# A change to a kernel

A Trainium2 kernel in Tile for eight cores. Each change is traced through the code before it is run; then its result is given, and at the end why.

## The inputs

From the reference program:

~~~python
kernel_name = 'mk_prb_d1_jaxref_r4_40b166'
_drawn_inputs = setup_float32
def setup_float32(seed: int=0):
    np.random.seed(seed)
    _w = jnp.asarray
    def _L0_attn_setup():
        import jax, jax.numpy as jnp
        import numpy as np
        import math
        FACTOR = 1
        key = jax.random.key(0)
        x = jax.random.normal(key, (8, 128, 1024), dtype=jnp.float32)
        return {'x': x}
    _L0_attn_in = _L0_attn_setup()
    def _L0_ffn_setup():
        import jax, jax.numpy as jnp
        import numpy as np
        _TRIPLES = [(1, 2, 3), (1, 4, 5), (1, 7, 6), (2, 4, 6), (2, 5, 7), (3, 4, 7), (3, 6, 5)]
        def _oct_struct():
            S = np.zeros((8, 8, 8), np.float32)
            S[0, 0, 0] = 1.0
            for i in range(1, 8):
                S[0, i, i] = 1.0
                S[i, 0, i] = 1.0
                S[i, i, 0] = -1.0
            for a, b, c in _TRIPLES:
                for x, y, z in ((a, b, c), (b, c, a), (c, a, b)):
                    S[x, y, z] = 1.0
                    S[y, x, z] = -1.0
            return jnp.asarray(S)
        S_OCT = _oct_struct()
        N_EMBD = 1024
        HIDDEN = 2732
        def ternary_dequant(W):
            scale = jnp.mean(jnp.abs(W))
            Wq = scale * jnp.clip(jnp.round(W / scale), -1.0, 1.0)
            return W + jax.lax.stop_gradient(Wq - W)
        def oct_ternary_linear(xp, W):
            Wq = ternary_dequant(W)
            M = jnp.einsum('jik,jod->koid', S_OCT, Wq)
            return jnp.einsum('...id,koid->...ko', xp, M)
        key = jax.random.key(0)
        k1, k2, k3, k4 = jax.random.split(key, 4)
        B, T = (2, 512)
        d8, h8 = (N_EMBD // 8, HIDDEN // 8)
        std_in = 1.0 / np.sqrt(N_EMBD)
        std_h = 1.0 / np.sqrt(HIDDEN)
        return {'x': jax.random.normal(k1, (B, T, N_EMBD), jnp.float32), 'w_gate': jax.random.normal(k2, (8, h8, d8), jnp.float32) * std_in, 'w_up': jax.random.normal(k3, (8, h8, d8), jnp.float32) * std_in, 'w_down': jax.random.normal(k4, (8, d8, h8), jnp.float32) * std_h}
    _L0_ffn_in = _L0_ffn_setup()
    _d = {'L0_attn_x': _L0_attn_in['x'], 'L0_ffn_w_gate': _L0_ffn_in['w_gate'], 'L0_ffn_w_up': _L0_ffn_in['w_up'], 'L0_ffn_w_down': _L0_ffn_in['w_down']}
    _x0 = _d['L0_attn_x']
    _d['L0_attn_x'] = jax.random.normal(jax.random.fold_in(jax.random.key(0), 1), (1, 2048, 1024), dtype=_x0.dtype)
    del _x0
    return _d
def setup_float32(seed=0):
    import zlib
    import numpy as np
    out = dict(_drawn_inputs(seed))
    spreads = {}
    factors = {}
    for name, (base, spread) in spreads.items():
        noise = np.random.default_rng([zlib.crc32(name.encode()), seed]).standard_normal(out[name].shape)
        drawn = base * np.exp(spread * noise) if base else spread * noise
        out[name] = jnp.asarray(drawn.astype(out[name].dtype))
    for name, factor in factors.items():
        out[name] = (out[name] * factor).astype(out[name].dtype)
    return out
def setup_inputs():
    return {k: jnp.asarray(v).astype(jnp.bfloat16) for k, v in setup_float32(0).items()}
~~~

## The kernel

This version passes the check below.

~~~python
import itertools
from contextlib import ExitStack
import numpy as np
import ml_dtypes
from concourse import mybir, bass
from concourse.masks import make_identity
from concourse.libnrt import PhysicalAddress, get_dma_mask_from_physical
from concourse.kernels.custom_comms.subchip_allgather import logical_to_physical_core_id
A = mybir.AluOpType
F = mybir.ActivationFunctionType
BF = mybir.dt.bfloat16
F32 = mybir.dt.float32
U32 = mybir.dt.uint32
L = 1024
H8 = 341
CH = ((0, 128), (128, 128), (256, 85))
NW = 8 * H8 * 128
WARM = (9, 3)
def input_shard_spec():
    eight = ("core_a", "core_b", "hbm")
    return {
        "L0_attn_x": (None, eight, None),
        "L0_ffn_w_gate": (eight, None, None),
        "L0_ffn_w_up": (eight, None, None),
        "L0_ffn_w_down": (None, eight, None),
    }
def _oct_signs():
    sg = np.zeros((8, 8), int)
    sg[0, 0] = 1
    for i in range(1, 8):
        sg[0, i] = sg[i, 0] = 1
        sg[i, i] = -1
    for a, b, c in ((1, 2, 3), (1, 4, 5), (1, 7, 6), (2, 4, 6), (2, 5, 7), (3, 4, 7), (3, 6, 5)):
        for x, y in ((a, b), (b, c), (c, a)):
            sg[x, y] = 1
            sg[y, x] = -1
    return sg
SG = _oct_signs()
def _chi(c, i):
    return -1 if bin(c & i).count("1") & 1 else 1
def _blocks(xv, wv, av):
    flip = lambda v, i: -1 if v and i == 3 else 1
    found = {}
    for A, B, a, e in itertools.product(range(2), range(2), range(4), range(4)):
        bad = []
        for k, i in itertools.product(range(4), range(4)):
            sg = SG[(4 * A + k) ^ (4 * B + i), 4 * B + i]
            if sg != _chi(e, k) * flip(av[A], k) * _chi(a, i) * flip(xv[A, B], i) * flip(wv[A, B], k ^ i):
                bad.append((k, i, sg))
        if len(bad) == 4:
            found.setdefault((A, B), (a, e, bad))
    assert len(found) == 4, sorted(found)
    return found
AB = [(A, B) for A in range(2) for B in range(2)]
GXV, GWV, GAV = {(A, B): 1 - (A ^ B) for A, B in AB}, {k: 1 for k in AB}, (0, 0)
GBLK = _blocks(GXV, GWV, GAV)
DXV, DWV, DAV = {(A, B): 1 - B for A, B in AB}, {(A, B): 1 - A for A, B in AB}, (0, 1)
DBLK = _blocks(DXV, DWV, DAV)
def _tables():
    n = np.arange(512)[:, None] - 511.5
    k = np.arange(1, 513)[None, :]
    ca = np.cos(2 * np.pi * k * n / L)
    cb = np.sin(2 * np.pi * k * n / L)
    kk = np.arange(1, 513)[:, None]
    t = np.arange(1, 513)[None, :]
    ck = np.where(kk == 512, 1.0, 2.0) / L
    cc = -ck * (1.0 - np.cos(2 * np.pi * ((kk * t) % L) / L))
    b = lambda m: np.ascontiguousarray(m.reshape(4, 128, 512).transpose(1, 0, 2)).astype(ml_dtypes.bfloat16)
    return b(ca), b(cb), b(cc)
def kernel(tc, ins, outs):
    nc = tc.nc
    V, S, G, P = nc.vector, nc.scalar, nc.gpsimd, nc.tensor
    x = ins["L0_attn_x"]
    out = outs[0]
    ta, tb, tcc = _tables()
    ta, tb, tcc = (nc.inline_tensor(m, name=nm) for m, nm in ((ta, "dct"), (tb, "dst"), (tcc, "corr")))
    GROUP = [list(range(8))]
    PIECES = [(0, 0, 512), (0, 512, 1024), (1, 0, 256), (1, 256, 512), (1, 512, 768), (1, 768, 1024)]
    with (
        tc.sbuf_pool(name="sb", bufs=1) as pool,
        tc.sbuf_pool(name="wk", bufs=2) as wk,
        tc.psum_pool(name="ps", bufs=1) as ps,
        tc.tile_pool(name="dr", bufs=1, space=bass.MemoryType.DRAM) as dpool,
        ExitStack() as ctx,
    ):
        def bank(i, shape, dtype=F32):
            return ps.tile(shape, dtype, name=f"bank{i}", tag=f"bank{i}")
        def behind(a, b, sync=True):
            a, b = (getattr(i, "ins", i) for i in (a, b))
            cls = mybir.DependencyClass.Sync if sync else mybir.DependencyClass.NoSync
            tc.add_manual_dep(a, b.name, mybir.DependencyInfo(cls, mybir.DependencyReason.DATA), reason="leaves the DMA engines or the engine to the exchange")
        sums = pool.tile([128, 8, 8], F32, name="sums")
        WR = [pool.tile([128, 8, 2 * sz], BF, name=f"wr{c}") for c, (_, sz) in enumerate(CH)]
        DR = pool.tile([128, 8, 4 * 384], BF, name="DR")
        every = [pool.tile([128, 7, c1 - c0], BF, name=f"every{i}") for i, (_, c0, c1) in enumerate(PIECES)]
        cc = ctx.enter_context(tc.collective(replica_groups=GROUP, shared_outs=[sums[:], *[w[:] for w in WR], DR[:], *[e[:] for e in every]], sems=5 + len(PIECES)))
        ident = pool.tile([128, 128], BF, name="ident")
        make_identity(nc, ident[:])
        negated = pool.tile([128, 128], BF, name="negated")
        G.tensor_scalar(negated[:], ident[:], -1.0, None, A.mult)
        ones = pool.tile([128, 128], F32, name="ones")
        V.memset(ones[:], 1.0)
        pre = pool.tile([128, 1], F32, name="pre")
        mhalf = pool.tile([128, 1], F32, name="mhalf")
        G.memset(mhalf[:], -0.5)
        minus = pool.tile([128, 2], F32, name="minus")
        G.memset(minus[:], -1.0)
        rb = pool.tile([128, 2], F32, name="rb")
        G.iota(rb[:], [[128 * 2048, 2]], base=0, channel_multiplier=2048, allow_small_or_imprecise_dtypes=True)
        euler = pool.tile([128, 2, 3], F32, name="euler")
        G.memset(euler[:], float(np.e))
        m192 = pool.tile([128, 1], F32, name="m192")
        V.memset(m192[:], -192.0)
        warm = pool.tile([128, 512], BF, name="warm")
        V.memset(warm[:], 0.0)
        asum = pool.tile([128, 8], F32, name="asum")
        V.memset(asum[:], 0.0)
        SD = pool.tile([128, 4, 3, 8, 16], BF, name="SD")
        tern = pool.tile([128, 3, 2, 4, 16], BF, name="tern")
        half = pool.tile([128, 3, 2, 4, 16], BF, name="half")
        V.memset(SD[64:128, 0:4:3, 2], 0.0)
        V.memset(tern[64:128, 2], 0.0)
        rawm = pool.tile([128, 2, 2, 128], BF, name="rawm")
        rawt = pool.tile([128, 2, 128], BF, name="rawt")
        rawd = pool.tile([128, H8], BF, name="rawd")
        wg, wu = (ins["L0_ffn_" + nm] for nm in ("w_gate", "w_up"))
        main = lambda w: w[0, 0:256, :].rearrange("(c p) d -> p c d", p=128)
        xs = pool.tile([128, 2, 1024], BF, name="xs")
        for t in range(2):
            nc.sync.dma_start(out=xs[:, t], in_=x[0, t * 128:(t + 1) * 128, :])
        nc.scalar.dma_start(out=rawm[:, 1], in_=main(wu))
        nc.scalar.dma_start(out=rawm[:, 0], in_=main(wg))
        nc.sync.dma_start(out=rawd[:], in_=ins["L0_ffn_w_down"].rearrange("j o d -> (j o) d"))
        for m, w in enumerate((wg, wu)):
            nc.sync.dma_start(out=rawt[:85, m], in_=w[0, 256:H8, :])
        CA = pool.tile([128, 4, 512], BF, name="CA", tag="tCA")
        CB = pool.tile([128, 4, 512], BF, name="CB", tag="tCB")
        CC = pool.tile([128, 4, 512], BF, name="CC")
        nc.sync.dma_start(out=CA[:], in_=ta[:])
        late = [nc.sync.dma_start(out=m[:], in_=tm[:]) for m, tm in ((CB, tb), (CC, tcc))]
        tot = pool.tile([128, 4], F32, name="tot")
        scale = pool.tile([128, 4], F32, name="scale")
        inv = pool.tile([128, 3], F32, name="inv")
        sud = pool.tile([128, 1], F32, name="sud")
        sud2 = pool.tile([128, 2], F32, name="sud2")
        SW = [pool.tile([128, 2, sz], BF, name=f"sw{c}") for c, (_, sz) in enumerate(CH)]
        st = pool.tile([128, 2, 2, 6], F32, name="st")
        mv = pool.tile([128, 2, 2], F32, name="mv")
        ve = pool.tile([128, 2], F32, name="ve")
        rstd = pool.tile([128, 2], F32, name="rstd")
        xn = pool.tile([128, 2, 1024], BF, name="xn")
        xx = dpool.tile([256, 2, 1024], BF, name="xx")
        early = pool.tile([128, 3, 2048], BF, name="early", tag="early")
        fold = early[:, 0].rearrange("p (e t f) -> p e t f", e=2, t=2)
        fT = early[:, 1].rearrange("p (e c f) -> p e c f", e=2, c=4)
        xu = early[:, 2].rearrange("p (h i f) -> p h i f", h=2, i=4)
        X2 = pool.tile([128, 2, 8, 256], BF, name="X2")
        XH = pool.tile([128, 2, 8, 256], BF, name="XH")
        AX = mybir.AxisListType
        E = mybir.EngineType
        def quantise(aps, eng):
            for ap, m in aps:
                eng.tensor_scalar(ap, ap, inv[:ap.shape[0], m:m + 1], 192.0, A.mult, A.add)
            for ap, m in aps:
                eng.tensor_scalar(ap, ap, 191.0, 193.0, A.max, A.min)
        def spread(c):
            sz = CH[c][1]
            b = sb[:, c]
            for m in range(2):
                P.transpose(b[:, m, :sz], rawm[:, m, c] if c < 2 else rawt[:sz, m], ident[:sz, :sz])
            return S.activation(SW[c][:], b[:, :, :sz], F.Identity, bias=m192[:])
        def send(c):
            inc = cc.remote_dma_broadcast_einops(WR[c][:], SW[c][:].rearrange("p m o -> p (m o)"), remote_sem=cc.sems[1 + c], repeat="R p f -> S p R f")
            cc.wait_inc(cc.sems[1 + c], inc, acquire=[WR[c][:]])
        def xh(A_, eng):
            for B in range(2):
                v = GXV[A_, B]
                for z in range(2):
                    op = eng.tensor_tensor(XH[:, v, 4 * B + z:4 * B + 4:2], xu[:, B, 0::2], xu[:, B, 3::-2] if v else xu[:, B, 1::2], A.subtract if z else A.add)
            return op
        WH = [pool.tile([128, 8, 2 * sz], BF, name=f"wh{c}") for c, (_, sz) in enumerate(CH)]
        wu_ = {}
        def hadamard(c, eng, level, zs=(0, 1)):
            f = 2 * CH[c][1]
            if level == 0 and zs[0] == 0:
                wu_[c] = pool.tile([128, 2, 4, f], BF, name=f"wu{c}", tag=("wu0", "tCA", "tCB")[c])
            u = wu_[c]
            w = WR[c][:].rearrange("p (h j) f -> p h j f", h=2)
            o = WH[c][:].rearrange("p (h j) f -> p h j f", h=2)
            for z in zs:
                if level == 0:
                    op = eng.tensor_tensor(u[:, :, 2 * z:2 * z + 2], w[:, :, 0:2], w[:, :, 2:4], A.subtract if z else A.add)
                else:
                    op = eng.tensor_tensor(o[:, :, z::2], u[:, :, 0::2], u[:, :, 3::-2], A.subtract if z else A.add)
            return op
        hT = pool.tile([128, 8, 3, 256], BF, name="hT")
        HH = pool.tile([128, 8, 3, 256], BF, name="HH", tag="early")
        STEPS = [(ch, A_, 0, 256) for ch in range(2) for A_ in range(2)] + [(2, A_, t0, 128) for t0 in (0, 128) for A_ in range(2)]
        KBANK = [(2, 3, 0, 2), (3, 0, 2, 3), (0, 2, 3, 0), (1, 2, 3, 0)] + [(0, 1)] * 4
        CBANK = [(5, 6, 7, 4)] * 4 + [(5, 6), (7, 4), (5, 6), (4, 1)]
        SHORT = 2 * CH[2][1]
        HALVED = (4, 5, 6)
        gk, gv, had, sil, up, hu = ({} for _ in range(6))
        small = []
        def tick():
            for f in small.pop(0) if small else ():
                f()
        def corrections(n):
            ch, A_, t0, w = STEPS[n]
            sz, g = CH[ch][1], 512 // w
            banks = iter(CBANK[n])
            if ch == 2:
                for q in range(2):
                    b = had[n, q] = bank(next(banks), [128, 2, SHORT])
                    bad = [(kc - 2 * q, 4 * B + ic, (4 * A_ + kc) ^ (4 * B + ic), sg) for B in range(2) for kc, ic, sg in GBLK[A_, B][2] if kc // 2 == q]
                    for i, (z, xc, j, sg) in enumerate(bad):
                        P.matmul(b[:, z], lhsT=X2[:, 0 if sg > 0 else 1, xc, t0:t0 + w], rhs=WR[ch][:, j], start=i == 0, stop=False, skip_group_check=True)
                return
            for m in range(2):
                for q in range(4 // g):
                    b = had[n, m, q] = bank(next(banks), [128, g, w])
                    i = 0
                    for z in range(g):
                        for B in range(2):
                            for kc, ic, sg in GBLK[A_, B][2]:
                                if kc == g * q + z:
                                    j = (4 * A_ + kc) ^ (4 * B + ic)
                                    P.matmul(b[:sz, z], lhsT=WR[ch][:, j, m * sz:(m + 1) * sz], rhs=X2[:, 0 if sg > 0 else 1, 4 * B + ic, t0:t0 + w], start=i == 0, stop=False, skip_group_check=True)
                                    i += 1
        def scratch(name, shape, w, **kw):
            t = wk.tile([128, int(np.prod(shape)) * 256], BF, name=name, **kw)[:, :int(np.prod(shape)) * w]
            return t.rearrange("p (m c t) -> p m c t", m=shape[0], c=4) if len(shape) == 2 else t.rearrange("p (c t) -> p c t", c=4)
        def short(name, f=SHORT, **kw):
            return wk.tile([128, 8 * 256], BF, name=name, **kw)[:, :4 * f].rearrange("p (c f) -> p c f", c=4)
        def products(n, ms=(0, 1)):
            ch, A_, t0, w = STEPS[n]
            sz, g = CH[ch][1], 512 // w
            if ch == 2:
                if ms[0] == 0:
                    gk[n] = short("gk")
                for q in ms:
                    b = bank(KBANK[n][q], [128, 2, SHORT])
                    for z in range(2):
                        c = 2 * q + z
                        for B in range(2):
                            a, e, _ = GBLK[A_, B]
                            P.matmul(b[:, z], lhsT=XH[:, GXV[A_, B], 4 * B + (c ^ e ^ a), t0:t0 + w], rhs=WH[ch][:, 4 * (A_ ^ B) + (c ^ e)], start=B == 0, stop=B == 1)
                    S.mul(gk[n][:, 2 * q:2 * q + 2], b[:], 0.125)
                return
            if ms[0] == 0:
                gk[n] = scratch("gk", (2, 4), w)
            for m in ms:
                for q in range(4 // g):
                    b = bank(KBANK[n][m * (4 // g) + q], [128, g, w])
                    for z in range(g):
                        c = g * q + z
                        for B in range(2):
                            a, e, _ = GBLK[A_, B]
                            P.matmul(b[:sz, z], lhsT=WH[ch][:, 4 * (A_ ^ B) + (c ^ e), m * sz:(m + 1) * sz], rhs=XH[:, GXV[A_, B], 4 * B + (c ^ e ^ a), t0:t0 + w], start=B == 0, stop=B == 1)
                    S.mul(gk[n][:sz, m, g * q:g * q + g], b[:sz], 0.125)
        def combine(n, parts=(slice(0, 2),)):
            ch, A_, t0, w = STEPS[n]
            sz = CH[ch][1]
            if ch == 2:
                gv[n] = short("gv")
                gu = short("gu", bufs=1) if n not in HALVED else gv[n]
                for z in range(2):
                    V.tensor_tensor(gu[:, 2 * z:2 * z + 2], gk[n][:, 0:2], gk[n][:, 2:4], A.subtract if z else A.add)
                yield
                if n in HALVED:
                    return
                for z in range(2):
                    V.tensor_tensor(gv[n][:, z::2], gu[:, 0::2], gu[:, 1::2], A.subtract if z else A.add)
                yield
                return
            gu = scratch("gu", (2, 4), w, bufs=1)
            gv[n] = scratch("gv", (2, 4), w)
            for ms in parts:
                for z in range(2):
                    tick()
                    V.tensor_tensor(gu[:sz, ms, 2 * z:2 * z + 2], gk[n][:sz, ms, 0:2], gk[n][:sz, ms, 2:4], A.subtract if z else A.add)
                yield
                for z in range(2):
                    tick()
                    V.tensor_tensor(gv[n][:sz, ms, z::2], gu[:sz, ms, 0::2], gu[:sz, ms, 1::2], A.subtract if z else A.add)
                yield
        def inject(n, ms=(0, 1)):
            ch, A_, t0, w = STEPS[n]
            sz, g = CH[ch][1], 512 // w
            if ch == 2:
                sil[n], up[n] = (wk.tile([128, 4 * 256], BF, name=nm)[:, :4 * sz].rearrange("p (c f) -> p c f", c=4) for nm in ("sil", "up"))
                for q in ms:
                    b = had[n, q]
                    ks = slice(2 * q, 2 * q + 2)
                    if n in HALVED:
                        P.matmul(b[:], lhsT=ident[:], rhs=gv[n][:, 2 * q].unsqueeze(1).to_broadcast([128, 2, SHORT]), start=False, stop=False, skip_group_check=True)
                        for z in range(2):
                            P.matmul(b[:, z], lhsT=(ident, negated)[z][:], rhs=gv[n][:, 2 * q + 1], start=False, stop=True, skip_group_check=True)
                    else:
                        P.matmul(b[:], lhsT=ident[:], rhs=gv[n][:, ks], start=False, stop=True, skip_group_check=True)
                    S.activation(sil[n][:, ks], b[:, :, :sz], F.Silu, scale=scale[:, 0:1])
                    S.copy(up[n][:, ks], b[:, :, sz:])
                return
            if ms[0] == 0:
                sil[n] = scratch("sil", (4,), w)
                up[n] = scratch("up", (4,), w)
            for m in ms:
                for q in range(4 // g):
                    b = had[n, m, q]
                    ks = slice(g * q, g * q + g)
                    P.matmul(b[:sz], lhsT=ident[:sz, :sz], rhs=gv[n][:sz, m, ks], start=False, stop=True, skip_group_check=True)
                    if m == 0:
                        S.activation(sil[n][:sz, ks], b[:sz], F.Silu, scale=scale[:sz, 0:1])
                    else:
                        S.copy(up[n][:sz, ks], b[:sz])
        hrow = {}
        def upright(t0, i):
            sz = CH[2][1]
            b = bank(i, [128, 8, 128], BF)
            for k in range(8):
                P.transpose(b[:sz, k], hrow[t0][:, k], ident[:])
            for h in range(2):
                S.copy(hT[:sz, 4 * h:4 * h + 4, 2, t0:t0 + 128], b[:sz, 4 * h:4 * h + 4])
            def chain():
                u = wk.tile([128, 4 * 256], BF, name="hu", bufs=3)[:, :].rearrange("p (h c t) -> p h c t", h=2, c=4)[:sz]
                ht = hT[:sz, :, 2, t0:t0 + 128].rearrange("p (h c) t -> p h c t", h=2)
                for z in range(2):
                    V.tensor_tensor(u[:, :, 2 * z:2 * z + 2], ht[:, :, 0:2], ht[:, :, 2:4], A.subtract if z else A.add)
                yield
                for h in range(2):
                    for z in range(2):
                        V.tensor_tensor(HH[:sz, 4 * h + z:4 * h + 4:2, 2, t0:t0 + 128], u[:, h, 0::2], u[:, h, 3::-2] if DXV[0, h] else u[:, h, 1::2], A.subtract if z else A.add)
                yield
            return chain()
        def multiply(n):
            ch, A_, t0, w = STEPS[n]
            sz, g = CH[ch][1], 512 // w
            if ch == 2:
                if A_ == 0:
                    hrow[t0] = pool.tile([128, 8, sz], BF, name=f"hrow{t0}", tag="tCB" if t0 else "tCA")
                V.tensor_tensor(hrow[t0][:, 4 * A_:4 * A_ + 4], sil[n], up[n], A.mult)
                yield
                return
            ht = hT[:sz, 4 * A_:4 * A_ + 4, ch, t0:t0 + w]
            for q in range(4 // g):
                ks = slice(g * q, g * q + g)
                tick()
                V.tensor_tensor(ht[:, ks], sil[n][:sz, ks], up[n][:sz, ks], A.mult)
            yield
            hu[n] = scratch("hu", (4,), w, bufs=3)
            for z in range(2):
                tick()
                V.tensor_tensor(hu[n][:sz, 2 * z:2 * z + 2], ht[:, 0:2], ht[:, 2:4], A.subtract if z else A.add)
            yield
        def hidden(n):
            ch, A_, t0, w = STEPS[n]
            sz = CH[ch][1]
            for z in range(2):
                V.tensor_tensor(HH[:sz, 4 * A_ + z:4 * A_ + 4:2, ch, t0:t0 + w], hu[n][:sz, 0::2], hu[n][:sz, 3::-2] if DXV[0, A_] else hu[n][:sz, 1::2], A.subtract if z else A.add)
            yield
        def weave(*chains):
            chains = [itertools.chain(*c) if isinstance(c, tuple) else c for c in chains]
            while chains:
                chains = [c for c in chains if next(c, c) is not c]
        order = ctx.enter_context(ExitStack())
        order.enter_context(tc.manual_schedule(engines={E.DVE, E.Activation, E.Pool, E.PE}))
        S.activation(pre[:], ones[:, 0:1], F.Silu)
        wb = bank(3, [128, 512])
        def idle(n):
            for _ in range(n):
                P.matmul(wb[:], lhsT=warm[:, :128], rhs=warm[:], start=True, stop=True)
        idle(WARM[0])
        junk = pool.tile([128, 256], BF, name="junk")
        for t in range(2):
            for h in range(2):
                V.bn_stats(st[:, t, h], xs[:, t, h * 512:(h + 1) * 512])
            V.bn_aggr(mv[:, t], st[:, t])
            G.tensor_scalar(ve[:, t:t + 1], mv[:, t, 1:2], 1e-5, None, A.add)
            G.tensor_tensor(rstd[:, t:t + 1], ve[:, t:t + 1], mhalf[:], A.pow)
        for m in range(2):
            S.activation(junk[:].rearrange("p (c d) -> p c d", c=2), rawm[:, m], F.Abs, accum_out=asum[:, 2 * m:2 * m + 1])
        for m in range(2):
            last = S.activation(junk[:85, 0:128], rawt[:85, m], F.Abs, accum_out=asum[:85, 2 * m + 1:2 * m + 2])
        for d in late:
            behind(d, last)
        V.tensor_reduce(asum[:, 4:5], rawd[:], AX.X, A.add, apply_absolute_value=True)
        inc = cc.remote_dma_broadcast_einops(sums[:], asum[:], remote_sem=cc.sems[0], repeat="R p f -> S p R f")
        cc.wait_inc(cc.sems[0], inc, acquire=[sums[:]])
        fb = [bank(4 + e, [128, 4, 256], BF) for e in range(2)]
        xb = [bank(6 + h, [128, 4, 256], BF) for h in range(2)]
        tk = [slice(t * 128, (t + 1) * 128) for t in range(2)]
        def norm(t):
            V.tensor_scalar(xn[:, t], xs[:, t], mv[:, t, 0:1], rstd[:, t:t + 1], A.subtract, A.mult)
        def foldup(t, e):
            (G if e else V).tensor_tensor(fold[:, e, t], xn[:, t, 0:512], xn[:, t, 1023:511:-1], A.subtract if e else A.add)
        def rows(t):
            for c in range(8):
                P.transpose(xb[c // 4][:, c % 4, tk[t]], xn[:, t, c * 128:(c + 1) * 128], ident[:])
        def folds(t, e):
            for c in range(4):
                P.transpose(fb[e][:, c, tk[t]], fold[:, e, t, c * 128:(c + 1) * 128], ident[:])
        norm(0)
        rows(0)
        norm(1)
        rows(1)
        for e in range(2):
            for t in range(2):
                foldup(t, e)
        for t in range(2):
            folds(t, 0)
        b = bank(0, [128, 64])
        P.matmul(b[:], lhsT=ones[:], rhs=sums[:].rearrange("p r c -> p (r c)"), start=True, stop=True)
        for t in range(2):
            folds(t, 1)
        for e in range(2):
            for c2 in range(2):
                S.copy(fT[:, e, 2 * c2:2 * c2 + 2], fb[e][:, 2 * c2:2 * c2 + 2])
        double = lambda q: V.tensor_scalar(X2[:, 0, 4 * q:4 * q + 4], xb[q][:], 2.0, None, A.mult)
        double(0)
        V.tensor_reduce(tot[:], b[:].rearrange("p (r c z) -> p c r z", c=4, z=2), AX.XY, A.add)
        V.tensor_scalar(scale[:], tot[:], 1.0 / NW, None, A.mult)
        V.reciprocal(inv[:], scale[:, 0:3])
        quantise([(rawm[:, m], m) for m in range(2)], V)
        db = [bank(kc, [128, 2, 256]) for kc in range(4)]
        def dft(e, c2, kc):
            for c in (2 * c2, 2 * c2 + 1):
                P.matmul(db[kc][:, e], lhsT=(CA, CB)[e][:, c, kc * 128:(kc + 1) * 128], rhs=fT[:, e, c], start=e == 0 and c == 0, stop=c == 3, skip_group_check=True)
        for kc in range(4):
            dft(0, 0, kc)
        sb = bank(4, [128, 3, 2, 128], BF)
        spread(0)
        for kc in range(4):
            dft(0, 1, kc)
        spread(1)
        send(0)
        quantise([(rawt[:85, m], m) for m in range(2)], G)
        send(1)
        G.tensor_tensor(sud[:], scale[:, 1:2], scale[:, 2:3], A.mult)
        G.tensor_scalar(sud2[:, 0:1], sud[:], 2.0, None, A.mult)
        G.tensor_scalar(sud2[:, 1:2], sud[:], 0.25, None, A.mult)
        double(1)
        xv_ = X2[:, 0].rearrange("p (h i) t -> p h i t", h=2)
        for z in range(2):
            V.tensor_tensor(xu[:, :, 2 * z:2 * z + 2], xv_[:, :, 0:2], xv_[:, :, 2:4], A.subtract if z else A.add)
        xh(0, V)
        quantise([(rawd[:], 2)], V)
        PT = pool.tile([128, 4, 256], BF, name="PT")
        for q in range(2):
            S.mul(X2[:, 1, 4 * q:4 * q + 4], xb[q][:], -2.0)
        for kc in range(4):
            for c2 in range(2):
                dft(1, c2, kc)
        spread(2)
        send(2)
        xh(1, G)
        hadamard(0, V, 0)
        for kc in range(4):
            sq = wk.tile([128, 2, 256], BF, name="sq")
            S.activation(sq[:], db[kc][:], F.Square)
            V.tensor_tensor(PT[:, kc], sq[:, 0], sq[:, 1], A.add)
        h0 = hadamard(0, V, 1)
        for t in range(2):
            behind(nc.sync.dma_start(out=xx[t * 128:(t + 1) * 128], in_=xn[:, t].unsqueeze(1).to_broadcast([128, 2, 1024])), h0)
        corrections(0)
        b = bank(3, [128, 3, 128], BF)
        for c, (d0, sz) in enumerate(CH):
            P.transpose(b[:sz, c], rawd[:, d0:d0 + sz], ident[:])
        for cs, sz in ((slice(0, 2), 128), (slice(2, 3), 85)):
            S.activation(tern[:sz, cs].rearrange("p c h j o -> p c (h j o)"), b[:sz, cs], F.Identity, bias=m192[:sz])
            S.mul(SD[:sz, 0, cs].rearrange("p c j o -> p c (j o)"), tern[:sz, cs].rearrange("p c h j o -> p c (h j o)"), sud2[:sz, 0:1])
        nm = pool.tile([128, 2], F32, name="nm")
        v8 = pool.tile([128, 2, 8], F32, name="v8")
        i8 = pool.tile([128, 2, 8], U32, name="i8")
        cb = [bank(t, [128, 512]) for t in range(2)]
        for t in range(2):
            for kc in range(4):
                P.matmul(cb[t][:], lhsT=PT[:, kc, tk[t]], rhs=CC[:, kc], start=kc == 0, stop=kc == 3)
        def largest(t):
            V.max(v8[:, t], cb[t][:])
            V.max_index(i8[:, t], v8[:, t], cb[t][:])
        largest(0)
        hadamard(1, G, 0, (0,))
        hadamard(1, V, 0, (1,))
        products(0)
        apart = (slice(0, 1), slice(1, 2))
        weave(combine(0, apart))
        for cs, sz in ((slice(0, 2), 128), (slice(2, 3), 85)):
            V.tensor_scalar(SD[:sz, 3, cs].rearrange("p c j o -> p c (j o)"), SD[:sz, 0, cs].rearrange("p c j o -> p c (j o)"), -1.0, None, A.mult)
        ch_ = lambda ap: ap.rearrange("p c h j o -> p (c h) (j o)")
        for z in range(2):
            V.tensor_tensor(ch_(half[:, :, :, 2 * z:2 * z + 2]), ch_(tern[:, :, :, 0:2]), ch_(tern[:, :, :, 2:4]), A.subtract if z else A.add)
        for wv in range(2):
            for z in range(2):
                dst = SD[:, 1 + wv].rearrange("p c (h j) o -> p (c h) j o", h=2)[:, :, z::2]
                hv = half[:].rearrange("p c h j o -> p (c h) j o")
                V.tensor_tensor(dst, hv[:, :, 0::2], hv[:, :, 3::-2] if wv else hv[:, :, 1::2], A.subtract if z else A.add)
        products(1)
        weave(combine(1))
        inject(0)
        largest(1)
        hadamard(1, G, 1)
        inc = cc.remote_dma_broadcast_einops(DR[:], SD[:].rearrange("p v c j o -> p (v c j o)"), remote_sem=cc.sems[4], repeat="R p f -> S p R f")
        cc.wait_inc(cc.sems[4], inc, acquire=[DR[:]])
        wt = pool.tile([128, 2, 4], F32, name="wt")
        hadamard(2, G, 0)
        hadamard(2, G, 1)
        G.memset(wt[:, :, 0], 1.0)
        G.tensor_tensor(wt[:, :, 1:4], euler[:], v8[:, :, 0:3], A.pow)
        DV = DR[:].rearrange("p r (v c j o) -> p v c j r o", v=4, c=3, j=8)
        def step(n, parts=(slice(0, 2),)):
            for m in range(2):
                products(n + 1, (m,))
                inject(n, (m,))
            weave(combine(n + 1, parts))
        tf = pool.tile([128, 2, 3], F32, name="tf")
        msk = pool.tile([128, 2, 3], F32, name="msk")
        n12 = pool.tile([128, 2, 1], F32, name="n12")
        off = pool.tile([128, 2, 2, 3], U32, name="off")
        mir = pool.tile([128, 2, 3], F32, name="mir")
        ws = pool.tile([128, 2], F32, name="ws")
        bc = pool.tile([128, 2, 2], F32, name="bc")
        offset = lambda t, z: V.tensor_scalar(off[:, t, z], (mir if z else tf)[:, t], rb[:, t:t + 1], None, A.add)
        small += [
            [lambda: V.tensor_scalar(tf[:], i8[:, :, 0:3], 1.0, None, A.add)],
            [lambda: V.tensor_scalar(msk[:], tf[:], 512.0, None, A.not_equal), lambda: V.tensor_scalar(mir[:], tf[:], -2.0, 1024.0, A.mult, A.add)],
            [lambda: V.tensor_tensor(n12[:], msk[:, :, 0:1], msk[:, :, 1:2], A.mult), lambda: offset(0, 0)],
            [lambda: V.tensor_scalar(msk[:, :, 2:3], n12[:], -1.0, 1.0, A.mult, A.add), lambda: offset(1, 0)],
            [lambda: V.tensor_tensor(mir[:], mir[:], msk[:], A.mult)],
            [lambda: V.tensor_tensor(mir[:], mir[:], tf[:], A.add)],
            [lambda: offset(0, 1), lambda: offset(1, 1)],
        ]
        weave(multiply(0))
        corrections(1)
        step(1, apart)
        while small:
            tick()
        gat = pool.tile([128, 2, 3, 1024], BF, name="gat")
        xflat = xx[:].flatten().unsqueeze(1)
        def gather(t, z):
            for s in range(3):
                G.indirect_dma_start(out=gat[:, t, s], out_offset=None, in_=xflat, in_offset=bass.IndirectOffsetOnAxis(ap=off[:, t, z, s:s + 1], axis=0),
                                     **(dict(compute_op=A.add) if z else {}))
        gather(0, 0)
        gather(1, 0)
        weight = lambda t: G.tensor_scalar(wt[:, t], wt[:, t], ws[:, t:t + 1], None, A.mult)
        G.tensor_scalar(msk[:], msk[:], 0.5, 0.5, A.mult, A.add)
        G.tensor_scalar(nm[:], mv[:, :, 0], -1.0, None, A.mult)
        G.tensor_tensor(wt[:, :, 1:4], wt[:, :, 1:4], msk[:], A.mult)
        G.tensor_tensor(ws[:], wt[:, :, 1], wt[:, :, 2], A.add)
        G.tensor_tensor(ws[:], ws[:], wt[:, :, 3], A.add)
        G.tensor_scalar(ws[:], ws[:], 2.0, 1.0, A.mult, A.add)
        G.tensor_tensor(ws[:], ws[:], minus[:], A.pow)
        weight(0)
        weight(1)
        G.tensor_tensor(bc[:, 0], wt[:, :, 0], rstd[:], A.mult)
        G.tensor_tensor(bc[:, 1], bc[:, 0], nm[:], A.mult)
        G.tensor_scalar(bc[:, 0], bc[:, 0], 1.0, None, A.add)
        weave(multiply(1))
        corrections(2)
        gather(0, 1)
        gather(1, 1)
        step(2, apart)
        dg = pool.tile([128, 2, 3, 128], BF, name="dg")
        base = xn
        def diagonals(t, eng):
            for k in range(3):
                if eng is S:
                    S.mul(dg[:, t, k], ident[:], wt[:, t, 1 + k:2 + k])
                else:
                    eng.tensor_scalar(dg[:, t, k], ident[:], wt[:, t, 1 + k:2 + k], None, A.mult)
        def own(t):
            G.tensor_scalar(base[:, t], xs[:, t], bc[:, 0, t:t + 1], bc[:, 1, t:t + 1], A.mult, A.add)
        ot = xs
        kb, pb, vs = {}, {}, {}
        joined = set()
        def down(t, A_, chs, i=None):
            if chs[0] == 0:
                kb[t, A_] = bank(i, [128, 4, 128])
            b = kb[t, A_]
            for ch in chs:
                sz = CH[ch][1]
                for c in range(4):
                    for B in range(2):
                        a, e, _ = DBLK[A_, B]
                        P.matmul(b[:, c], lhsT=HH[:sz, 4 * B + (c ^ e ^ a), ch, tk[t]], rhs=DV[:sz, 1 + DWV[A_, B], ch, 4 * (A_ ^ B) + (c ^ e)],
                                 start=ch == 0 and c == 0 and B == 0, stop=ch == 2, skip_group_check=True)
        def spreadout(t, A_, own_too=True):
            kk = wk.tile([128, 4, 128], BF, name="kk")
            S.activation(kk[:], kb[t, A_][:], F.Copy, scale=sud2[:, 1:2])
            u = wk.tile([128, 4, 128], BF, name="u")
            v = vs[t, A_] = wk.tile([128, 4, 128], BF, name="v")
            def chain():
                for z in range(2):
                    V.tensor_tensor(u[:, 2 * z:2 * z + 2], kk[:, 0:2], kk[:, 2:4], A.subtract if z else A.add)
                yield
                V.tensor_tensor(v[:, 0::2], u[:, 0::2], u[:, 1::2], A.add)
                if DAV[A_]:
                    V.tensor_tensor(v[:, 1], u[:, 0], u[:, 1], A.subtract)
                    V.tensor_tensor(v[:, 3], u[:, 3], u[:, 2], A.subtract)
                else:
                    V.tensor_tensor(v[:, 1::2], u[:, 0::2], u[:, 1::2], A.subtract)
                yield
                if own_too:
                    V.tensor_tensor(v[:].rearrange("p k o -> p (k o)"), v[:].rearrange("p k o -> p (k o)"), base[:, t, 512 * A_:512 * A_ + 512], A.add)
                    yield
            return chain()
        def piece(i, chs, at=None):
            t, c0, c1 = PIECES[i]
            A_ = c0 // 512
            if chs[0] == 0:
                pb[i] = bank(at, [128, (c1 - c0) // 128, 128])
            b = pb[i]
            n = 0
            for ch in chs:
                sz = CH[ch][1]
                if ch == 2:
                    for k in range(3):
                        P.matmul(b[:], lhsT=dg[:, t, k], rhs=gat[:, t, k, c0:c1], start=False, stop=False, skip_group_check=True)
                for k8 in range(c0 // 128, c1 // 128):
                    for B in range(2):
                        for kc, ic, sg in DBLK[A_, B][2]:
                            if kc == k8 - 4 * A_:
                                P.matmul(b[:, k8 - c0 // 128], lhsT=hT[:sz, 4 * B + ic, ch, tk[t]], rhs=DV[:sz, 0 if sg > 0 else 3, ch, k8 ^ (4 * B + ic)],
                                         start=ch == 0 and n == 0, stop=ch == 2, skip_group_check=True)
                                n += 1
        def finish(i):
            t, c0, c1 = PIECES[i]
            A_ = c0 // 512
            o = ot[:, t, c0:c1].rearrange("p (k o) -> p k o", o=128)
            V.tensor_tensor(o, o if i in joined else pb[i][:], vs[t, A_][:, c0 // 128 - 4 * A_:c1 // 128 - 4 * A_], A.add)
            yield
        def join(i):
            t, c0, c1 = PIECES[i]
            joined.add(i)
            V.tensor_tensor(ot[:, t, c0:c1], pb[i][:].rearrange("p k o -> p (k o)"), base[:, t, c0:c1], A.add)
            yield
        own(0)
        diagonals(1, G)
        own(1)
        weave(multiply(2))
        corrections(3)
        step(3)
        diagonals(0, S)
        weave(hidden(0))
        weave(multiply(3))
        corrections(4)
        piece(0, (0,), 3)
        products(5)
        weave(combine(5))
        weave(hidden(1))
        corrections(5)
        inject(4)
        weave(multiply(4))
        products(6)
        weave(combine(6))
        weave(hidden(2))
        inject(5)
        weave(multiply(5))
        weave(hidden(3))
        piece(0, (1,))
        corrections(6)
        down(0, 0, (0,), 2)
        chain = upright(0, 4)
        weave(chain)
        products(7)
        weave(combine(7))
        down(0, 0, (1,))
        piece(0, (2,))
        inject(6)
        down(0, 0, (2,))
        weave(multiply(6))
        weave(spreadout(0, 0))
        weave(finish(0))
        corrections(7)
        down(0, 1, (0, 1), 7)
        inject(7)
        down(0, 1, (2,))
        weave(multiply(7))
        weave(spreadout(0, 1))
        piece(1, (0, 1, 2), 0)
        chain = upright(128, 5)
        weave(chain, finish(1))
        down(1, 0, (0, 1), 3)
        piece(2, (0, 1, 2), 6)
        down(1, 1, (0, 1), 2)
        down(1, 0, (2,))
        first = spreadout(1, 0, False)
        weave((first, finish(2)), join(2))
        down(1, 1, (2,))
        first = spreadout(1, 1)
        piece(3, (0, 1, 2), 7)
        weave(first, (join(3), finish(3)))
        for i in (4, 5):
            piece(i, (0, 1, 2), (5, 0)[i - 4])
            weave(finish(i))
        order.close()
        orow = out[0].rearrange("(r t p) d -> p r t d", t=2, p=128)
        stores = "out"
        def store(q, ap, src):
            ins_ = q.dma_start(out=ap, in_=src)
            ins_ = getattr(ins_, "ins", ins_)
            tc.declare_no_dep(ins_, group=stores, reason="the stores write disjoint parts of the output")
            tc.add_to_no_dep_group(stores, ins_)
        for arm in tc.SwitchCoreId([E.Pool, E.SP], n=128):
            r = arm.logical % 8
            phys = [logical_to_physical_core_id(arm.logical - r + q, arm.node_id_4, trn_type="TRN2") for q in range(8)]
            masks = [get_dma_mask_from_physical(phys[q], phys[0]) for q in range(8)]
            pa = PhysicalAddress.from_phys(phys[0])
            for i, (t, c0, c1) in enumerate(PIECES):
                sem = cc.sems[5 + i]
                if r == 0:
                    store(nc.sync, orow[:, 0, t, c0:c1], ot[:, t, c0:c1])
                    cc.wait_inc(sem, sum(bin(k).count("1") for k in masks[1:]), acquire=[every[i][:]])
                    store(nc.sync, orow[:, 1:8, t, c0:c1], every[i][:])
                else:
                    cc.remote_dma(every[i][:, r - 1], ot[:, t, c0:c1], remote_sem=sem, pid=pa.pnc, routing_id=pa.rid, dma_engine_mask=masks[r])
~~~

## The check

Each version is built for the chip and then run in the instruction-level simulator with its race detector on. The run must end, and the outputs must be finite and agree with the reference within bounds. A version can fail by a data race, a semaphore race, a deadlock, NaN or inf, wrong values, a read of memory that it has not written, or a refusal by the build. The simulator fills memory that was never written with NaN and refuses most reads of bytes that still belong to an earlier tile. Tile gives a tile its slot at its first write; tiles of one tag take their slots in the order in which the code first writes them, while other ready work may be reordered; a deadlock over slots is found when the kernel is built.

## Change 1, to the kernel above

~~~diff
--- before.py
+++ after.py
@@ -76,6 +76,7 @@
     ta, tb, tcc = (nc.inline_tensor(m, name=nm) for m, nm in ((ta, "dct"), (tb, "dst"), (tcc, "corr")))
     GROUP = [list(range(8))]
     PIECES = [(0, 0, 512), (0, 512, 1024), (1, 0, 256), (1, 256, 512), (1, 512, 768), (1, 768, 1024)]
+    SENDS = [(0, 0, 256), (0, 256, 512), (0, 512, 768), (0, 768, 1024)] + PIECES[2:]
     with (
         tc.sbuf_pool(name="sb", bufs=1) as pool,
         tc.sbuf_pool(name="wk", bufs=2) as wk,
@@ -92,8 +93,8 @@
         sums = pool.tile([128, 8, 8], F32, name="sums")
         WR = [pool.tile([128, 8, 2 * sz], BF, name=f"wr{c}") for c, (_, sz) in enumerate(CH)]
         DR = pool.tile([128, 8, 4 * 384], BF, name="DR")
-        every = [pool.tile([128, 7, c1 - c0], BF, name=f"every{i}") for i, (_, c0, c1) in enumerate(PIECES)]
-        cc = ctx.enter_context(tc.collective(replica_groups=GROUP, shared_outs=[sums[:], *[w[:] for w in WR], DR[:], *[e[:] for e in every]], sems=5 + len(PIECES)))
+        every = [pool.tile([128, 7, c1 - c0], BF, name=f"every{i}") for i, (_, c0, c1) in enumerate(SENDS)]
+        cc = ctx.enter_context(tc.collective(replica_groups=GROUP, shared_outs=[sums[:], *[w[:] for w in WR], DR[:], *[e[:] for e in every]], sems=5 + len(SENDS)))
         ident = pool.tile([128, 128], BF, name="ident")
         make_identity(nc, ident[:])
         negated = pool.tile([128, 128], BF, name="negated")
@@ -626,8 +627,10 @@
         def finish(i):
             t, c0, c1 = PIECES[i]
             A_ = c0 // 512
-            o = ot[:, t, c0:c1].rearrange("p (k o) -> p k o", o=128)
-            V.tensor_tensor(o, o if i in joined else pb[i][:], vs[t, A_][:, c0 // 128 - 4 * A_:c1 // 128 - 4 * A_], A.add)
+            for d0 in range(c0, c1, 256 if t == 0 else 512):
+                d1 = min(c1, d0 + (256 if t == 0 else 512))
+                o = ot[:, t, d0:d1].rearrange("p (k o) -> p k o", o=128)
+                V.tensor_tensor(o, o if i in joined else pb[i][:, (d0 - c0) // 128:(d1 - c0) // 128], vs[t, A_][:, d0 // 128 - 4 * A_:d1 // 128 - 4 * A_], A.add)
             yield
         def join(i):
             t, c0, c1 = PIECES[i]
@@ -669,30 +672,30 @@
         inject(6)
         down(0, 0, (2,))
         weave(multiply(6))
-        weave(spreadout(0, 0))
+        first = spreadout(0, 0)
+        weave(first)
+        corrections(7)
+        inject(7)
+        down(0, 1, (0, 1, 2), 7)
+        weave(multiply(7))
+        second = spreadout(0, 1)
         weave(finish(0))
-        corrections(7)
-        down(0, 1, (0, 1), 7)
-        inject(7)
-        down(0, 1, (2,))
-        weave(multiply(7))
-        weave(spreadout(0, 1))
+        chain = upright(128, 5)
+        weave(second, chain)
         piece(1, (0, 1, 2), 0)
-        chain = upright(128, 5)
-        weave(chain, finish(1))
-        down(1, 0, (0, 1), 3)
+        weave(finish(1))
+        down(1, 0, (0, 1, 2), 3)
+        first = spreadout(1, 0)
         piece(2, (0, 1, 2), 6)
-        down(1, 1, (0, 1), 2)
-        down(1, 0, (2,))
-        first = spreadout(1, 0, False)
-        weave((first, finish(2)), join(2))
-        down(1, 1, (2,))
+        weave((first, finish(2)))
+        piece(3, (0, 1, 2), 7)
+        weave(finish(3))
+        down(1, 1, (0, 1, 2), 2)
         first = spreadout(1, 1)
-        piece(3, (0, 1, 2), 7)
-        weave(first, (join(3), finish(3)))
-        for i in (4, 5):
-            piece(i, (0, 1, 2), (5, 0)[i - 4])
-            weave(finish(i))
+        piece(4, (0, 1, 2), 5)
+        weave((first, finish(4)))
+        piece(5, (0, 1, 2), 0)
+        weave(finish(5))
         order.close()
         orow = out[0].rearrange("(r t p) d -> p r t d", t=2, p=128)
         stores = "out"
@@ -706,7 +709,7 @@
             phys = [logical_to_physical_core_id(arm.logical - r + q, arm.node_id_4, trn_type="TRN2") for q in range(8)]
             masks = [get_dma_mask_from_physical(phys[q], phys[0]) for q in range(8)]
             pa = PhysicalAddress.from_phys(phys[0])
-            for i, (t, c0, c1) in enumerate(PIECES):
+            for i, (t, c0, c1) in enumerate(SENDS):
                 sem = cc.sems[5 + i]
                 if r == 0:
                     store(nc.sync, orow[:, 0, t, c0:c1], ot[:, t, c0:c1])
~~~

### Trace

1. Hunks in order.
- `SENDS` is new: eight (t, c0, c1) entries, all 256 wide. Four replace the two 512-wide entries of `PIECES`, and the last four are `PIECES[2:]`.
- `every` and `sems=` follow `SENDS`: eight receive tiles [128, 7, 256] and 5 + 8 = 13 semaphores (before, six tiles and 11).
- `finish(i)` gets an inner loop that writes `ot` in 256-column parts for t = 0; it touches `pb[i]` and `vs`.
- The tail from `inject(6)` is reordered: `corrections(7)`, `inject(7)`, `down`, `spreadout`, `upright`, `piece`, `finish`. `join` is no longer called. Banks 0 to 7 and tags kk, u, v, hu, sil and up are involved.
- The output loop runs over `SENDS`, using `cc.sems[5 + i]` and `every[i]`.

2. Space. Before, each partition held 7 × 2 × (512 + 512 + 4 × 256) = 28672 bytes of `every`. After, 8 tiles × 7 × 256 × 2 = 28672 bytes, and 3584 is 28 × 128, so padding to a multiple of 128 adds nothing. The two extra semaphores are small against the 256 on the core, of which some are reserved. How the collective allocates its own is not printed.

3. Does `finish` still cover its region with matching shapes?
- i = 0: c0 = 0, c1 = 512, step 256. First trip d0 = 0, d1 = 256: `o` is [128, 2, 128], `pb[0][:, 0:2]` is [128, 2, 128], `vs[0,0][:, 0:2]` matches. Last trip d0 = 256: slices 2:4 throughout.
- i = 1: c0 = 512, A_ = 1. d0 = 512 gives pb 0:2 and v 4−4 : 6−4 = 0:2; d0 = 768 gives 2:4 in both.
- i = 3 (t = 1, 256 to 512): step 512, one trip, d1 = min(512, 768) = 512, pb 0:2, v 2:4.
- i = 5 (768 to 1024): pb 0:2, v 6−4 : 8−4 = 2:4.
`joined` stays empty, so the operand is always `pb`. One PSUM input and one SBUF input on the vector engine are legal.

4. Is the own term still added exactly once? The old `spreadout(1, 0, False)` left `base` out and `join(2)`, `join(3)` added it. Now `spreadout(1, 0)` uses `own_too=True`, so `v` gains `base[:, 1, 0:512]`, and `finish(2)` and `finish(3)` add `pb`. The A_ = 1 half of t = 1 keeps its form. `own(1)` is issued much earlier, so `base` is written; and `own(1)` read `xs` before `finish` overwrites `ot = xs`, a dependency that Tile tracks. The sum is the same apart from one bf16 rounding.

5. Could the bank order deadlock or lose live data? Each bank tag has one slot, so each new tenant needs the old tenant's last reader earlier in the engine orders.
- `corrections(7)`: CBANK[7] = (4, 1). Bank 4 held `upright(0, 4)`, read by `S.copy`; bank 1 held `products(7)` q = 1, read by `S.mul`. Both are earlier.
- `down(0, 1, ..., 7)`: bank 7 held `had[5, 0]`, read in `inject(5)`.
- `upright(128, 5)`: bank 5 held `had[6, 0]`, read in `inject(6)`.
- `piece(1, ..., 0)`: bank 0 held `products(7)` q = 0, already read.
- `down(1, 0, ..., 3)`: bank 3 held `pb[0]`; `weave(finish(0))` precedes.
- `piece(2, ..., 6)`: bank 6 held `had[6, 1]`, read in `inject(6)`.
- `piece(3, ..., 7)`: bank 7 held `kb[0, 1]`, read by the kk activation in `second = spreadout(0, 1)`.
- `down(1, 1, ..., 2)`: bank 2 held `kb[0, 0]`, read in the first `spreadout`.
- `piece(4, ..., 5)`: bank 5 was read by the copies in `upright`.
- `piece(5, ..., 0)`: bank 0 held `pb[1]`; `weave(finish(1))` precedes.
No tenant is displaced before its reader.

6. Does the moved order read anything too early?
- `inject(7)` needs `gv[7]` from `combine(7)` and `had[7, q]` from `corrections(7)`; both are above it. Its `sil` and `up` slots were last read by `multiply(5)`.
- `down(0, 1, (0, 1, 2), 7)` reads `HH` ch 2 for t = 0, written by the chain of `upright(0, 4)`, woven earlier. Chunk 0 and 1 writers are `hidden(0..3)`.
- `upright(128, 5)` reads all eight columns of `hrow[128]`: `multiply(6)` writes 0:4 and `multiply(7)` writes 4:8, both above.
- `down(1, ...)` and `piece(2..5)` read `HH` and `hT` ch 2, t = 1. The copies are issued inside `upright`, and `weave(second, chain)` writes `HH` before `down(1, 0, ...)`.
- `finish(1)` reads `vs[0, 1]` after `second` is fully woven. `finish(0)` reads `vs[0, 0]` after `weave(first)`.

7. Rotation of `v`, with two slots: tenants (0,0), (0,1), (1,0), (1,1). The third needs `finish(0)` done, which is issued before `first = spreadout(1, 0)`. The fourth needs `finish(1)`, also earlier, while `vs[1, 0]` stays in its own slot for `finish(2)` and `finish(3)`. `kk` and `u` have readers only inside their own chain, each drained before its slot returns. `hu` has three slots and its last tenant is read within `chain`. This rotation has no cycle.

8. Cross-engine order around the sixth and seventh steps. PE runs `inject(6)`, `down(0,0,(2,))`, `corrections(7)`, `inject(7)`, `down(0,1)`, transposes, `piece(1)`. Scalar runs silu and copies for 6, kk(0,0), silu and copies for 7, kk(0,1), hT copies. Vector runs `multiply(6)`, the first chain, `multiply(7)`, `finish(0)`, then `second` with `chain`. Each wait points to an item earlier in this joint order; the transposes wait on `multiply(7)`, which waits on `inject(7)`, already ahead.

9. Accumulation flags. `down` starts at `ch == 0 and c == 0 and B == 0`, clearing the bank's bits; the other columns then overwrite on their first write. With chs (0, 1, 2) in one call the bank is created once, by `chs[0] == 0`. `inject(7)` touches banks 4 and 1 only, not 7, so moving it ahead of `down` breaks no open group. `piece` likewise starts once, through n.

10. Sending. For i = 0 the peers send `ot[:, 0, 0:256]` into `every[0][:, r-1]`, [128, 256] both sides; i = 3 is 768 to 1024; i = 7 uses `cc.sems[12]`, the last of 13. Core 0 waits the popcounts of `masks[1:]` on a semaphore that belongs to that piece alone, so no other piece's increments can meet the wait. The store target `orow[:, 1:8, t, c0:c1]` is [128, 7, 256]. The eight column ranges tile both rows without overlap, so the no-dependency declaration among the stores remains true. The two `finish` halves of `ot` have separate writers, each tracked by region.

11. Forecast. No fault was found. The riskiest access is the reuse of bank 3 by `down(1, 0, (0, 1, 2), 3)` after `pb[0]`, closed by `weave(finish(0))` standing before it. The residual doubt is the unseen limit on collective semaphores and shared outputs. The version is expected to pass.

Verdict before the run: it passes the check (chance of passing: 88 in 100).

### Result

The version passed the check.

## Why change 1 passed

A near version read memory that it had not written, or went out of bounds:

~~~text
concourse.bass_interp.WorkerFailure: Worker process crashed during simulation: 1 (exit code 1), 2 (exit code 1), 3 (exit code 1), 4 (exit code 1), 5 (exit code 1), 6 (exit code 1), 7 (exit code 1), 8 (exit code 1)
Worker 1 raised RuntimeError: Attempt to read data for sbuf tensor v_1196 (id: 139) accessed memory that's potentially conflicting with
- v_1045 (line 592, id: 132)
(The other workers' errors are in this exception's `raised`, and on stderr.)
~~~

From that version to this one:

~~~diff
--- before.py
+++ after.py
@@ -76,5 +76,5 @@
     ta, tb, tcc = (nc.inline_tensor(m, name=nm) for m, nm in ((ta, "dct"), (tb, "dst"), (tcc, "corr")))
     GROUP = [list(range(8))]
-    PIECES = [(0, 0, 512), (0, 512, 1024), (1, 0, 256), (1, 256, 512), (1, 512, 896), (1, 896, 1024)]
+    PIECES = [(0, 0, 512), (0, 512, 1024), (1, 0, 256), (1, 256, 512), (1, 512, 768), (1, 768, 1024)]
     SENDS = [(0, 0, 256), (0, 256, 512), (0, 512, 768), (0, 768, 1024)] + PIECES[2:]
     with (
@@ -673,22 +673,20 @@
         down(0, 0, (2,))
         weave(multiply(6))
-        weave(spreadout(0, 0))
+        first = spreadout(0, 0)
+        weave(first)
+        corrections(7)
+        inject(7)
+        down(0, 1, (0, 1, 2), 7)
+        weave(multiply(7))
+        second = spreadout(0, 1)
         weave(finish(0))
-        corrections(7)
-        down(0, 1, (0, 1), 7)
-        inject(7)
-        down(0, 1, (2,))
-        weave(multiply(7))
-        weave(spreadout(0, 1))
-        piece(1, (0, 1), 0)
         chain = upright(128, 5)
-        piece(1, (2,))
-        weave((finish(1), chain))
-        down(1, 0, (0, 1), 3)
-        piece(2, (0, 1), 6)
-        down(1, 0, (2,))
-        piece(2, (2,))
-        weave(spreadout(1, 0))
-        weave(finish(2))
+        weave(second, chain)
+        piece(1, (0, 1, 2), 0)
+        weave(finish(1))
+        down(1, 0, (0, 1, 2), 3)
+        first = spreadout(1, 0)
+        piece(2, (0, 1, 2), 6)
+        weave((first, finish(2)))
         piece(3, (0, 1, 2), 7)
         weave(finish(3))
@@ -696,5 +694,5 @@
         first = spreadout(1, 1)
         piece(4, (0, 1, 2), 5)
-        weave(first, finish(4))
+        weave((first, finish(4)))
         piece(5, (0, 1, 2), 0)
         weave(finish(5))
~~~

The easiest break is reading `vs[1, 1]` before it is written. `spreadout(1, 1)` creates tile `v` but writes it only on the second trip of its generator; the first trip writes `u`. In `weave((first, finish(4)))` the inner tuple chains the two, so `finish(4)` starts only after `first` has written `v` and, on its third trip, added `base`. `weave((first, finish(2)))` does the same for `vs[1, 0]`.

The near version had `weave(first, finish(4))` without the tuple. `weave` takes one trip from each chain per round, so the vector queue got the `u` operations, then `finish(4)`'s read of `vs[1, 1]`, and only then the writes of `v`. The read is issued before any write of that tile, so no dependence on those writes can hold it back. The other lines that differ keep each reader of `vs` behind its writer: the near version runs `weave(spreadout(1, 0))` to its end before `weave(finish(2))`.

With two `v` slots, the fourth tenant reuses the second's, (0, 1). The message fits: reading `v_1196` meets memory conflicting with `v_1045`, which are the (1, 1) and (0, 1) tiles by the order of the code. The ids agree: from the one `v` to the other the code makes seven SBUF tiles (`hu`, then `kk`, `u` and `v` twice), and 139 − 132 = 7.

The rule comes from the code of `weave` and from the check: Tile gives a slot at first write, and most reads of bytes that still belong to an earlier tile are refused. Chip behaviour was not run.

The trace in hindsight. The forecast was right. Step 7 came nearest: it followed the four `v` tenants through two slots and set `finish(1)` before the fourth. The fragile place was not closed: step 6 checked `finish(1)` and `finish(0)` against their writers, but no step noted that the tuple in `weave((first, finish(4)))` orders write before read, and step 11 named bank 3 as the riskiest access instead. Steps 2 and 11 left open how the collective allocates its semaphores and shared outputs; the pass settles that 13 semaphores and eight receive tiles build.

To carry over. When a change regroups generator chains passed to a round-robin `weave`, run the rounds by hand and confirm that every read of a tile comes after its write, as it does when the chain reading the tile is chained behind the one that writes it.
